# A change to a kernel

A Trainium2 kernel in raw Bass. Each change is traced through the code before it is run; then its result is given, and at the end why.

## The inputs

From the reference program:

~~~python
kernel_name = 'mk_lm_tower_d1_tok_ids1024_r4_4e2a29'
~~~

The reference program's inputs, by name, type and shape:

~~~text
x: int32 [4, 512]
L0_tok_weight: float32 [256, 50257]
L0_tok_bias: float32 [256]
L0_attn_x_r: float32 [1, 1, 256]
L0_attn_x_w: float32 [1, 1, 256]
L0_attn_x_k: float32 [1, 1, 256]
L0_attn_x_v: float32 [1, 1, 256]
L0_attn_x_a: float32 [1, 1, 256]
L0_attn_x_g: float32 [1, 1, 256]
L0_attn_w0: float32 [1, 1, 256]
L0_attn_w1: float32 [256, 64]
L0_attn_w2: float32 [64, 256]
L0_attn_a0: float32 [1, 1, 256]
L0_attn_a1: float32 [256, 64]
L0_attn_a2: float32 [64, 256]
L0_attn_v0: float32 [1, 1, 256]
L0_attn_v1: float32 [256, 32]
L0_attn_v2: float32 [32, 256]
L0_attn_g1: float32 [256, 128]
L0_attn_g2: float32 [128, 256]
L0_attn_k_k: float32 [1, 1, 256]
L0_attn_k_a: float32 [1, 1, 256]
L0_attn_r_k: float32 [4, 64]
L0_attn_Wr: float32 [256, 256]
L0_attn_Wk: float32 [256, 256]
L0_attn_Wv: float32 [256, 256]
L0_attn_Wo: float32 [256, 256]
L0_attn_ln_w: float32 [256]
L0_attn_ln_b: float32 [256]
L0_ffn_w_red: float32 [256, 16]
L0_ffn_wg: float32 [8, 16]
L0_ffn_W1: float32 [8, 256, 512]
L0_ffn_b1: float32 [8, 512]
L0_ffn_W2: float32 [8, 512, 256]
L0_ffn_b2: float32 [8, 256]
~~~

## The kernel

This version passes the check below. Parts that the changes do not touch are left out, as marked.

~~~python
import functools
from contextlib import ExitStack
import concourse.bass as bass
from concourse import mybir
F32 = mybir.dt.float32
U32 = mybir.dt.uint32
ALU = mybir.AluOpType
ACT = mybir.ActivationFunctionType
AX = mybir.AxisListType
B, T, C = 4, 512, 256
H, HS = 4, 64
L = 32
TILES = T // L
CH = 2
SLABS = TILES // CH
BLK = CH * B
NT = BLK * L
UN = CH * H
GR = 2 * H
SL = CH * L
E, HID, G = 8, 512, 16
HC = HID // 128
# ... lines 23 to 38 stand in the diff
          ("before", 128), ("tile_rows", TILES), ("tile_no", SORTED), ("slots", 128), ("row_no", TILES), ("spare_no", SORTED), ("mixes", 2 * len(MIXES)), ("headed", 2 * len(HEADED)), ("r_k_of", H),
          ("ln_rows", 2 * C)]
def routed(step):
    return ROUTE.index(step) + 1
def turns():
    steps = [(step[:step.index(":")], int(step[step.index(":") + 1:])) for step in ORDER]
    least, most = min(ahead for _, ahead in steps), max(ahead for _, ahead in steps)
    for turn in range(-most, SLABS - least):
        for step, ahead in steps:
            if 0 <= turn + ahead < SLABS:
                yield step, turn + ahead
def build(nc, table, tokens, tok_bias, consts, W, w1, w2, a1, a2, v1, v2, g1, g2, w_red, wg, W1, W2, b2, kept, out):
    ctx = ExitStack()
    with ctx:
# ... lines 53 to 59 stand in the diff
            for d in dims:
                n *= d
            flat = arena[:, at[0]:at[0] + n]
            at[0] += n
            assert at[0] <= WORDS, at[0]
            if len(dims) == 1:
                return flat
            names = "abcdef"[:len(dims)]
            return flat.rearrange(f"p ({' '.join(names)}) -> p {' '.join(names)}",
                                  **{k: d for k, d in zip(names[:-1], dims[:-1])})
# ... lines 70 to 77 left out
        less_k_a, less_mean, vmean, less_least, lifted_least = carve(2), carve(CH), carve(UN), carve(1), carve(1)
        ln_w, ln_b = cst["ln_rows"][:, 0:C], cst["ln_rows"][:, C:2 * C]
        stats = carve(CH, 6)
        stats2 = carve(TILES, 6)
        moments, moments2 = carve(CH, 2), carve(TILES, 2)
        stdev, rstd = carve(CH), carve(CH)
# ... lines 84 to 86 left out
        zero_row = carve(C)
# ... lines 88 to 96 stand in the diff
        mix = [carve(2, NT) for _ in range(3)]
# ... lines 98 to 111 stand in the diff
        ysq, yn, z = carve(CH, C), carve(CH, C), carve(CH, C)
        yvar, yrs = carve(UN), carve(UN)
        zT = carve(2, NT)
# ... lines 115 to 121 stand in the diff
        ones_sb, keep_e = carve(128), carve(E * TILES)
# ... lines 123 to 128 stand in the diff
        place_e, place_f, slot_f, first_f = carve(TILES, E), carve(TILES), carve(TILES), carve(TILES)
# ... lines 130 to 141 left out
        ps = ctx.enter_context(nc.psum_tensor("ps", [128, 8, 512], F32))
# ... lines 143 to 154 left out
        def after(engine, name, n, most=None):
            if n > 0:
                engine.wait_ge(s[name], n if most is None else min(n, most))
        def quarter(b):
            return slice(L * b, L * b + L)
        def half(e):
            return slice(HS * e, HS * e + HS)
        def by_group(x):
            return x.rearrange("p (g c t) -> p g c t", g=GR, c=CH)
        def pair(x, h2):
            return x[:, h2 * NT:(h2 + 1) * NT]
        def chunk(x, h2, c):
            return x[:, h2 * NT + c * 128:h2 * NT + (c + 1) * 128]
        def flat(x):
            return x.rearrange("p a b -> p (a b)")
        def per_unit(x):
            return x.rearrange("p c (h i) -> p (c h) i", h=H)
        @block.sync
        def _(sp):
# ... lines 174 to 187 left out
            def keep(i):
                of = kept[1 + i * CH * 128:1 + (i + 1) * CH * 128, :].rearrange("(c p) (w x) -> p c w x", p=128, w=2)
                sp.wait_ge(s["slab_ok"], i + 1)
                sp.dma_start(of[:, :, 1, :], res[:, i * CH:(i + 1) * CH, :]).then_inc(s["res_kept"], 16)
                sp.wait_ge(s["xn2_ok"], i + 1)
                sp.dma_start(of[:, :, 0, :], xn2[:, i * CH:(i + 1) * CH, :]).then_inc(s["xn2_kept"], 16)
# ... lines 194 to 202 stand in the diff
                e = sp.value_load(owner[0:1, q:q + 1], min_val=0, max_val=E - 1)
                sp.dma_start(W1_s[q % WB], W1[bass.ds(e, 1)].rearrange("e p x -> (e p) x")).then_inc(s[f"w1_in{q % WB}"], 16)
            sp.wait_ge(s["owner_u"], 1)
# ... lines 206 to 208 left out
        def _(pool):
# ... lines 210 to 215 left out
                                        ).then_inc(s[f"rows_in{t // CH}" if t < 2 * CH else "rows_in"], 16)
# ... lines 217 to 223 stand in the diff
                    P.tensor_tensor(rows, rows, bias_rows.unsqueeze(1).broadcast_to([128, CH, C]), ALU.add).then_inc(s["res_ok"], 1)
                elif step == "P.lv":
                    pool.wait_ge(s["v_ok"], n)
                    P.tensor_tensor(v2nd, v, v, ALU.subtract).then_inc(s["vd_ok"], 1)
                elif step == "P.vga":
                    pool.wait_ge(s["vg_ok"], n)
                    pool.wait_ge(s["vd_ok"], n)
                    P.tensor_tensor(v2nd, v2nd, vgate, ALU.mult).then_inc(s["vs_ok"], 1)
# ... lines 232 to 241 stand in the diff
                    pool.wait_ge(s["rtv_ok"], n)
# ... lines 243 to 254 stand in the diff
                pool.indirect_dma_start(out=x_s[q % XB].rearrange("p w x -> p (w x)"), out_offset=None, in_=kept[:, :],
                                        in_offset=bass.IndirectOffsetOnAxis(ap=rows_u[:, q:q + 1], axis=0)
# ... lines 257 to 272 left out
        def _(act):
            A = nc.scalar
            A.preload_act_table_set("natural_log_exp_and_others")
# ... lines 276 to 282 stand in the diff
                    act.wait_ge(s["sd1_ok"], n)
                    A.activation(rstd[:, 0:CH], stdev[:, 0:CH], ACT.Exp, scale=-0.5).then_inc(s["rstd1_ok"], 1)
# ... lines 285 to 289 left out
                elif step == "F.xT":
# ... lines 291 to 293 left out
                    act.wait_ge(s["xT_ps"], n)
                    A.copy(xT[:, :, 1:CH + 1, :], ps[:, 0, :].rearrange("p (a c t) -> p a c t", a=2, c=CH)).then_inc(s["xT_ok"], 1)
                elif step == "P.k":
                    act.wait_ge(s["k_ps"], n)
                    A.copy(k, ps[:, 1, :])
                    after(act, "ar_ok", i)
                    for h2 in range(2):
                        last = A.activation(pair(kk, h2), pair(ps[:, 1, :], h2), ACT.Identity, scale=head_of["k_k"][:, h2:h2 + 1])
# ... lines 302 to 335 left out
                elif step == "P.g":
                    act.wait_ge(s["g_ps"], n)
# ... lines 338 to 345 stand in the diff
                elif step == "P.norm":
# ... lines 347 to 352 left out
                elif step == "P.rt":
                    act.wait_ge(s["rt_ps"], n)
                    after(act, "rtv_ok", i)
# ... lines 356 to 377 stand in the diff
                elif step == "O.red":
# ... lines 379 to 382 left out
                elif step == "N.rs":
                    rows = slice(i * CH, (i + 1) * CH)
# ... lines 385 to 407 left out
                elif step == "E.fold" and i == EARLY:
                    act.wait_ge(s["wl_ps"], 1)
                    A.copy(flat(wl), ps[:, 0, 0:2 * E]).then_inc(s["wl_ok"], 1)
                elif step == "O.zT":
                    act.wait_ge(s["zT_ps"], n)
                    A.copy(flat(zT), ps[:, 7, :]).then_inc(s["zT_ok"], 1)
            for step, i in turns():
                emit(step, i)
            act.wait_ge(s["dif_ok"], 1)
            A.activation(ex, ex, ACT.Exp).then_inc(s["exp_ok"], 1)
            A.preload_act_table_set("gelu_and_others")
# ... lines 419 to 436 left out
        def _(dve):
# ... lines 438 to 448 left out
            V.memset(state, 0.0)
# ... lines 450 to 457 stand in the diff
            V.tensor_scalar(less_k_a, head_of["k_a"], -1.0, 1.0, ALU.mult, ALU.add).then_inc(s["zeroed"], 1)
# ... lines 459 to 461 left out
            def mixed(j):
                for p in range(2):
                    last = V.scalar_tensor_tensor(out=mix[j % 3][:, p, :], in0=xx[:, p].rearrange("p b t -> p (b t)"),
                                                  scalar=mixed_by[MIXES[j]][:, p:p + 1],
                                                  in1=xT[:, p, 1:CH + 1, :].rearrange("p c t -> p (c t)"),
# ... lines 467 to 473 stand in the diff
                    V.tensor_tensor(xn, res[:, i * CH:(i + 1) * CH, :], bias_rows.unsqueeze(1).broadcast_to([128, CH, C]), ALU.add).then_inc(s["biased"], 1)
# ... lines 475 to 504 left out
                elif step == "P.key":
# ... lines 506 to 509 left out
                    V.scalar_tensor_tensor(out=bn, in0=kk, scalar=-1.0, in1=iclr, op0=ALU.mult, op1=ALU.mult).then_inc(s["key_ok"], 1)
# ... lines 511 to 520 stand in the diff
                    dve.wait_ge(s["invp_ok"], n)
                    V.tensor_tensor(kP, k, invp, ALU.mult).then_inc(s["kP_ok"], 1)
                elif step == "P.bP":
                    V.tensor_tensor(bP, bn, invp, ALU.mult).then_inc(s["bP_ok"], 1)
                elif step == "P.vc":
                    dve.wait_ge(s["v2_ok"], n)
                    V.reduce_sum(vsum, per_unit(v2nd), axis=AX.X).then_inc(s["vsum_ok"], 1)
# ... lines 528 to 533 stand in the diff
                    V.tensor_tensor(n_b[par], ps[:, 2, :].rearrange("p (u x) -> p u x", u=UN), within, ALU.mult).then_inc(s["nb_ok"], 1)
# ... lines 535 to 541 left out
                elif step == "Q.X0":
                    dve.wait_ge(s["x_ps"], 4 * i + 1)
                    V.tensor_tensor(y_t, ps[:, 4, 0:UN * L].rearrange("p (u t) -> p u t", u=UN),
# ... lines 545 to 551 stand in the diff
                    dve.wait_ge(s["x_ps"], 4 * i + 2)
                    V.tensor_tensor(y_t, ps[:, 4, 0:UN * L].rearrange("p (u t) -> p u t", u=UN),
# ... lines 554 to 560 stand in the diff
                    dve.wait_ge(s["x_ps"], 4 * i + 3)
                    V.tensor_tensor(y_t, ps[:, 4, 0:UN * L].rearrange("p (u t) -> p u t", u=UN),
# ... lines 563 to 569 stand in the diff
                    dve.wait_ge(s["x_ps"], 4 * i + 4)
                    V.tensor_tensor(y_t, ps[:, 4, 0:UN * L].rearrange("p (u t) -> p u t", u=UN),
# ... lines 572 to 578 stand in the diff
                elif step == "Q.S1":
# ... lines 580 to 586 stand in the diff
                    V.reduce_sum(yvar, per_unit(ysq), axis=AX.X).then_inc(s["yvar_ok"], 1)
                elif step == "O.yn":
# ... lines 589 to 591 left out
                elif step == "O.add":
                    dve.wait_ge(s["res_ok"], n)
                    dve.wait_ge(s["o_ps"], n)
                    rows = res[:, i * CH:(i + 1) * CH, :].rearrange("p t c -> p (t c)")
                    V.tensor_tensor(rows, ps[:, 7, :], rows, ALU.add).then_inc(s["slab_ok"], 1)
# ... lines 597 to 636 left out
                elif step == "E.turn" and i == EARLY:
                    dve.wait_ge(s["wginv_ok"], 1)
                    V.tensor_scalar(wgn[0:E, :], wg_sb[0:E, :], wgs[0:E, 2:3], None, ALU.mult).then_inc(s["wgn_ok"], 1)
            for step, i in turns():
                emit(step, i)
            V.tensor_tensor(ex, logits, top[:, :, 0:1].broadcast_to([128, TILES, E]), ALU.subtract).then_inc(s["dif_ok"], 1)
            dve.wait_ge(s["ffn_set"], 2)
            dve.wait_ge(s["tot_ps"], 1)
            V.tensor_tensor_scan(upto_t.rearrange("p e t -> p (e t)"), keep_e, ps[:, 4, 128:256], 0.0, ALU.mult, ALU.add).then_inc(s["route"], 1)
# ... lines 646 to 722 left out
        def _(pe):
# ... lines 724 to 742 left out
            def to_tokens(src, bank):
                for c in range(CH):
# ... lines 745 to 752 stand in the diff
                    after(pe, "lv_ok", i)
# ... lines 754 to 763 left out
                elif step == "P.r":
# ... lines 765 to 768 left out
                    headed(w_sb["r"], mix[1], 2).then_inc(s["r_ps"], 1)
                elif step == "P.v":
# ... lines 771 to 780 stand in the diff
                elif step == "P.lwa":
# ... lines 782 to 825 left out
                elif step == "P.M":
                    pe.wait_ge(s["bP_ok"], n)
                    for hp in range(2):
                        for part, (src, bank) in enumerate(((bP, 2), (kP, 3))):
                            if hp:
                                pe.wait_ge(s["m_half"], 2 * i + part + 1)
                            for c in range(CH):
                                for h in (hp, hp + 2):
# ... lines 834 to 1042 stand in the diff
                    last.then_inc(s["zT_ps"], 1)
                elif step[:3] == "R.T" and i == SLABS - 1:
# ... lines 1045 to 1071 left out
                elif step == "O.out":
                    after(pe, "s_ok0", i + 2, 1 * SLABS)
                    pe.wait_ge(s["zT_ok"], n)
                    by_token(w_sb["o"], zT, 7).then_inc(s["o_ps"], 1)
            for step, i in turns():
                emit(step, i)
            mm = nc.tensor.matmul
            pe.wait_ge(s["onehot_ok"], SLABS)
# ... lines 1080 to 1131 left out
    P = "L0_attn_"
# ... lines 1133 to 1187 left out
~~~

## The check

Each version is built for the chip and then run in the instruction-level simulator with its race detector on. The run must end, and the outputs must be finite and agree with the reference within bounds. A version can fail by a data race, a semaphore race, a deadlock, NaN or inf, wrong values, a read of memory that it has not written, or a refusal by the build. The simulator fills memory that was never written with NaN and refuses most reads of bytes that still belong to an earlier tile.

## Change 1, to the kernel above

~~~diff
--- before.py
+++ after.py
@@ -23,16 +23,23 @@
 FT = 4
 FN = FT * 128
 WB, XB = 3, 4
+DEEP = 3
 ROUTE = """scan_t more start tiles end base passed start2 place place2 place3 place_int slot_int slot base_no of_tile owner owner2 esum score spare""".split()
 SORTED = TILES + E - 1
 DECAY = -0.6065306597126334
 LIFT, LN2 = 20, 0.6931471805599453
 LN_EPS, GN_EPS, KEY_LEAST = 1e-5, 0.00064, 1e-24
-ORDER = """Q.X0:0 F.xn:2 P.norm:1 O.red:-1 R.T0:0 Q.T0:0 P.v:1 R.L0:0 Q.X1:0 P.lv:1 R.T1:0 Q.T1:0 P.lwa:1 R.L1:0 F.xT:2 O.yn:-1 N.st:-2
-Q.X2:0 P.vga:1 R.T2:0 F.xx:2 Q.T2:0 R.L2:0 P.key:1 P.wup:1 Q.W0:0 O.zT:-1 P.lg:1 N.rs:-2 Q.X3:0 R.T3:0 P.cum:1 P.vc:1 N.lm:-2 P.decay:1 N.xn:-2
-R.T6:-1 Q.T3:0 P.rt:1 R.L3:0 Q.A0:0 P.kP:1 P.ar:1 P.tokk:1 P.bP:1 Q.S0:0 R.T4:0 P.k:2 P.M:1 F.stats:3 F.rstd:3 P.q:1 O.out:-1 R.L6:-1 R.L4:0
-Q.W1:0 P.g:1 O.add:-1 R.T5:0 Q.A1:0 P.tokb:1 P.masks:1 Q.S1:0 R.L5:0 O.sq:0 P.r:2 R.T7:-2 R.L7:-2 E.norm:0 E.turn:0 E.fold:0""".split()
+ORDER = """Q.X0:0 F.xn:2 P.norm:1 P.v:1
+Q.T0:0 Q.W0:-1 P.lv:1 O.zT:-2 P.lwa:1
+Q.X1:0 Q.A0:-1 F.xT:2 P.vga:1 F.xx:2
+Q.T1:0 Q.S0:-1 P.key:1 P.wup:1 P.lg:1 O.out:-2
+Q.X2:0 Q.W1:-1 P.cum:1 P.vc:1 P.decay:1 P.rt:1 O.add:-2
+Q.T2:0 Q.A1:-1 P.kP:1 P.ar:1 P.k:2 N.st:-2 N.rs:-2 N.lm:-2 N.xn:-2
+Q.X3:0 Q.S1:-1 O.sq:-1 P.tokk:1 P.bP:1 P.q:1 F.stats:3 F.rstd:3 E.norm:0
+Q.T3:0 O.red:-1 P.M:1 P.g:1 O.yn:-1 P.masks:1 P.tokb:1 E.turn:0 E.fold:0 P.r:2
+R.T0:0 R.L0:0 R.T1:0 R.L1:0 R.T2:0 R.L2:0 R.T3:0 R.L3:0 R.T4:-1 R.L4:-1 R.T5:-1 R.L5:-1 R.T6:-2 R.L6:-2 R.T7:-2 R.L7:-2""".split()
 EARLY = 2
+ROUNDS_X, ROUNDS_T = ["Q.X0", "Q.X1", "Q.X2", "Q.X3"], ["Q.T0", "Q.T1", "Q.T2", "Q.T3"]
 MIXES = ["x_k", "x_r", "x_v", "x_w", "x_a", "x_g"]
 HEADED = ["k_k", "k_a", "a0"]
 CONSTS = [("ident", 128), ("ones_bd", 128), ("tri", B * SL), ("within", 2 * L), ("pairs", L), ("eye", L), ("low", 4 * L), ("iota", E),
@@ -53,7 +60,7 @@
         def sem(name):
             return ctx.enter_context(nc.semaphore(name))
         at = [0]
-        WORDS = 52000
+        WORDS = 53000
         arena = ctx.enter_context(nc.sbuf_tensor("arena", [128, WORDS], F32))
         def carve(*dims):
             n = 1
@@ -88,9 +95,10 @@
         ident = cst["ident"]
         shared = at[0]
         bias_rows = carve(C)
-        w_sb = {k: carve(2, C) for k in "rkvo"}
+        w_sb = {k: carve(2, C) for k in "rkv"}
         w1_sb, a1_sb, v1_sb, g1_sb = carve(2, 64), carve(2, 64), carve(2, 32), carve(2, 128)
         w2_sb, a2_sb, v2_sb, g2_sb = carve(C), carve(C), carve(C), carve(C)
+        w_sb["o"] = carve(2, C)
         xn = carve(CH, C)
         xT = carve(2, CH + 1, B * L)
         xx = carve(2, NT).rearrange("p a (b t) -> p a b t", b=BLK)
@@ -98,14 +106,14 @@
         low_v, low_w, low_a, low_g = carve(NT), carve(NT), carve(NT), carve(NT)
         r, k, kk, ksq, iclr, inv, t1, bn, rk = (carve(GR * SL) for _ in range(9))
         invp, kP, bP = (carve(GR * SL) for _ in range(3))
-        prod = [carve(2, B, SL + 1) for _ in range(2)]
-        ar = [carve(2, CH, B, 2 * L) for _ in range(2)]
+        prod = [carve(2, B, SL + 1) for _ in range(DEEP)]
+        ar = [carve(2, CH, B, 2 * L) for _ in range(DEEP)]
         state = carve(B, 2, HS)
         v, v2nd, vgate, sig_w, gate, rtv = (carve(CH, C) for _ in range(6))
         vsum, rt = carve(UN), carve(UN)
-        vc, gw, qg = ([carve(CH, C) for _ in range(2)] for _ in range(3))
+        vc, gw, qg = ([carve(CH, C) for _ in range(DEEP)] for _ in range(3))
         n_b, m_k = ([carve(UN, 2 * L) for _ in range(2)] for _ in range(2))
-        k_tok, b_tok = ([carve(UN, HS) for _ in range(2)] for _ in range(2))
+        k_tok, b_tok = ([carve(UN, HS) for _ in range(DEEP)] for _ in range(2))
         tu = [carve(2, UN, L) for _ in range(2)]
         y_t = carve(UN, L)
         w_s, sa = carve(C), carve(C)
@@ -115,7 +123,6 @@
         attn_end = at[0]
         xT2 = [carve(2, CH * 128) for _ in range(2)]
         W2_sb = carve(E * HC * C)
-        b2_sb = carve(E * C)
         wred_sb, wl = carve(2 * 128), carve(2, E)
         wg_sb, wgn, wgsq, wgT, wgs = carve(G), carve(G), carve(G), carve(E), carve(3)
         logits, ex, onehot = carve(TILES, E), carve(TILES, E), carve(TILES, E)
@@ -123,6 +130,7 @@
         top, topf = carve(TILES, E), carve(TILES)
         topi = carve(TILES, E).bitcast(U32)
         at[0] = shared
+        b2_sb = carve(E * C)
         esum, score = carve(TILES), carve(TILES)
         upto_t, start_t = carve(E, TILES), carve(E, TILES)
         more, tiles_e, end_e, base_e = carve(E, TILES), carve(E), carve(E), carve(E)
@@ -194,9 +202,12 @@
             keep(0)
             for e in range(E):
                 sp.dma_start(W2_sb[:, e * HC * C:(e + 1) * HC * C], W2[e]).then_inc(s["w2_in"], 16)
+            for i in range(1, SLABS - 1):
+                keep(i)
+            sp.wait_ge(s["m_ps"], SLABS)
+            sp.wait_ge(s["res_ok"], SLABS)
             sp.dma_start(b2_sb, b2[:, :]).then_inc(s["b2_in"], 16)
-            for i in range(1, SLABS):
-                keep(i)
+            keep(SLABS - 1)
             def load_w(q):
                 if q >= WB:
                     sp.wait_ge(s["pre_ok"], q - WB + 1)
@@ -217,7 +228,7 @@
             pool.wait_ge(s["consts_in"], 16)
             pool.wait_ge(s["bias_in"], 16)
             def emit(step, i):
-                n, par = i + 1, i % 2
+                n, par, deep = i + 1, i % 2, i % DEEP
                 if step == "F.stats":
                     pool.wait_ge(s["biased"], n)
                     rows = res[:, i * CH:(i + 1) * CH, :]
@@ -232,10 +243,11 @@
                     pool.wait_ge(s["vs_ok"], n)
                     P.tensor_tensor(v2nd, v2nd, v, ALU.add).then_inc(s["v2_ok"], 1)
                 elif step == "P.g":
-                    P.tensor_tensor(gw[par], gate, ln_w.unsqueeze(1).broadcast_to([128, CH, C]), ALU.mult)
+                    P.tensor_tensor(gw[deep], gate, ln_w.unsqueeze(1).broadcast_to([128, CH, C]), ALU.mult)
                 elif step == "P.vc":
                     pool.wait_ge(s["vmean_ok"], n)
-                    P.tensor_tensor(per_unit(vc[par]), per_unit(v2nd), vmean.unsqueeze(2).broadcast_to([128, UN, HS]), ALU.subtract).then_inc(s["vc_ok"], 1)
+                    after(pool, "s_ps", 2 * i - 4)
+                    P.tensor_tensor(per_unit(vc[deep]), per_unit(v2nd), vmean.unsqueeze(2).broadcast_to([128, UN, HS]), ALU.subtract).then_inc(s["vc_ok"], 1)
                 elif step == "P.q":
                     pool.wait_ge(s["rt_ok"], n)
                     P.tensor_tensor(per_unit(rtv), per_unit(v2nd), rt.unsqueeze(2).broadcast_to([128, UN, HS]), ALU.mult).then_inc(s["rtv_ok"], 1)
@@ -243,12 +255,12 @@
                     P.tensor_tensor(rtv, rtv, ln_b.unsqueeze(1).broadcast_to([128, CH, C]), ALU.add).then_inc(s["rtvb_ok"], 1)
                     pool.wait_ge(s["rtvb_ok"], n)
                     pool.wait_ge(s["g_ok"], n)
-                    P.tensor_tensor(qg[par], rtv, gate, ALU.mult)
+                    P.tensor_tensor(qg[deep], rtv, gate, ALU.mult)
                 elif step == "O.yn":
                     pool.wait_ge(s["yn_ok"], n)
-                    P.tensor_tensor(yn, yn, gw[par], ALU.mult).then_inc(s["yg_ok"], 1)
+                    P.tensor_tensor(yn, yn, gw[deep], ALU.mult).then_inc(s["yg_ok"], 1)
                     pool.wait_ge(s["yg_ok"], n)
-                    P.tensor_tensor(z, yn, qg[par], ALU.add).then_inc(s["z_ok"], 1)
+                    P.tensor_tensor(z, yn, qg[deep], ALU.add).then_inc(s["z_ok"], 1)
             for step, i in turns():
                 emit(step, i)
             def fetch(q):
@@ -276,7 +288,7 @@
             act.wait_ge(s["zeroed"], 2)
             act.wait_ge(s["consts_in"], 16)
             def emit(step, i):
-                n, par = i + 1, i % 2
+                n, par, deep = i + 1, i % 2, i % DEEP
                 if step == "F.rstd":
                     act.wait_ge(s["mom1_ok"], n)
                     A.activation(stdev[:, 0:CH], moments[:, 0:CH, 1], ACT.Ln, bias=eps_ln).then_inc(s["sd1_ok"], 1)
@@ -338,8 +350,9 @@
                     A.copy(flat(gate), ps[:, 0, :]).then_inc(s["g_ok"], 1)
                 elif step == "P.decay":
                     act.wait_ge(s["cum_ps"], n)
+                    after(act, "s_ok1", i - 2)
                     for h2 in range(2):
-                        last = A.activation(prod[par][:, h2, :, 1:SL + 1].rearrange("p b (c t) -> p c b t", c=CH),
+                        last = A.activation(prod[deep][:, h2, :, 1:SL + 1].rearrange("p b (c t) -> p c b t", c=CH),
                                             pair(ps[:, 2, :], h2).rearrange("p (c b t) -> p c b t", c=CH, b=B), ACT.Exp, scale=DECAY)
                     last
                     A.activation(invp, ps[:, 2, :], ACT.Exp, scale=-DECAY).then_inc(s["invp_ok"], 1)
@@ -356,22 +369,24 @@
                     A.copy(rt, ps[:, 1, 0:UN]).then_inc(s["rt_ok"], 1)
                 elif step == "P.tokk":
                     act.wait_ge(s["tokk_ps"], n)
-                    A.copy(flat(k_tok[par]), ps[:, 0, :]).then_inc(s["tokk_ok"], 1)
+                    after(act, "s_ps", 2 * i - 4)
+                    A.copy(flat(k_tok[deep]), ps[:, 0, :]).then_inc(s["tokk_ok"], 1)
                 elif step == "P.tokb":
                     act.wait_ge(s["tokb_ps"], n)
-                    A.copy(flat(b_tok[par]), ps[:, 1, :]).then_inc(s["tokb_ok"], 1)
+                    after(act, "s_ps", 2 * i - 4)
+                    A.copy(flat(b_tok[deep]), ps[:, 1, :]).then_inc(s["tokb_ok"], 1)
                 elif step == "Q.W0":
                     act.wait_ge(s["w_ps"], 2 * i + 1)
-                    A.copy(w_s, ps[:, 4, 0:C]).then_inc(s["w_ok"], 1)
+                    A.copy(w_s, ps[:, 6, C:2 * C]).then_inc(s["w_ok"], 1)
                 elif step == "Q.A0":
                     act.wait_ge(s["sa_ps"], 2 * i + 1)
-                    A.copy(sa, ps[:, 4, C:2 * C]).then_inc(s["sa_ok"], 1)
+                    A.copy(sa, ps[:, 6, C:2 * C]).then_inc(s["sa_ok"], 1)
                 elif step == "Q.W1":
                     act.wait_ge(s["w_ps"], 2 * i + 2)
-                    A.copy(w_s, ps[:, 4, 0:C]).then_inc(s["w_ok"], 1)
+                    A.copy(w_s, ps[:, 6, C:2 * C]).then_inc(s["w_ok"], 1)
                 elif step == "Q.A1":
                     act.wait_ge(s["sa_ps"], 2 * i + 2)
-                    A.copy(sa, ps[:, 4, C:2 * C]).then_inc(s["sa_ok"], 1)
+                    A.copy(sa, ps[:, 6, C:2 * C]).then_inc(s["sa_ok"], 1)
                 elif step == "O.sq":
                     act.wait_ge(s["y_ps"], 2 * i + 2)
                     A.activation(flat(ysq), ps[:, 5, :], ACT.Square).then_inc(s["ysq_ok"], 1)
@@ -450,8 +465,8 @@
             V.memset(xT, 0.0)
             V.memset(low_v[32:33, :], 1.0)
             V.memset(low_w[64:65, :], 1.0)
-            for par in range(2):
-                last = V.memset(prod[par], 1.0)
+            for deep in range(DEEP):
+                last = V.memset(prod[deep], 1.0)
             last.then_inc(s["zeroed"], 1)
             dve.wait_ge(s["zeroed"], 1)
             dve.wait_ge(s["consts_in"], 16)
@@ -467,7 +482,7 @@
                                                   op0=ALU.mult, op1=ALU.add)
                 return last
             def emit(step, i):
-                n, par = i + 1, i % 2
+                n, par, deep = i + 1, i % 2, i % DEEP
                 t_m, u_m = tu[par][:, 0], tu[par][:, 1]
                 if step == "F.stats":
                     dve.wait_ge(*((s["rows_in"], 16 * (TILES - 2 * CH)) if i > 1 else (s[f"rows_in{i}"], 16 * CH)))
@@ -511,10 +526,11 @@
                     dve.wait_ge(s["key_ok"], 3 * i + 2)
                     V.tensor_tensor(rk, r, k, ALU.mult).then_inc(s["rk_ok"], 1)
                 elif step == "P.ar":
+                    after(dve, "y_ps", 2 * i - 4)
                     for part, src in enumerate((kk, r)):
                         for h2 in range(2):
-                            upto = prod[par][:, h2, :, part:SL + part].rearrange("p b (c t) -> p c b t", c=CH)
-                            last = V.tensor_tensor(ar[par][:, h2, :, :, part * L:(part + 1) * L], pair(src, h2).rearrange("p (c b t) -> p c b t", c=CH, b=B),
+                            upto = prod[deep][:, h2, :, part:SL + part].rearrange("p b (c t) -> p c b t", c=CH)
+                            last = V.tensor_tensor(ar[deep][:, h2, :, :, part * L:(part + 1) * L], pair(src, h2).rearrange("p (c b t) -> p c b t", c=CH, b=B),
                                                    upto, ALU.mult)
                     last.then_inc(s["ar_ok"], 1)
                 elif step == "P.kP":
@@ -528,6 +544,7 @@
                     dve.wait_ge(s["vsum_ok"], n)
                     V.tensor_scalar(vmean, vsum, 1.0 / HS, None, ALU.mult).then_inc(s["vmean_ok"], 1)
                 elif step == "P.masks":
+                    after(dve, "y_ps", 2 * i - 2)
                     dve.wait_ge(s["m_ps"], n)
                     within = cst["within"].unsqueeze(1).broadcast_to([128, UN, 2 * L])
                     t_0, u_0 = tu[par][:, 0], tu[par][:, 1]
@@ -545,7 +562,7 @@
                                     cst["low"][:, 0 * L:1 * L].unsqueeze(1).broadcast_to([128, UN, L]), ALU.mult).then_inc(s["x_ok"], 1)
                 elif step == "Q.T0":
                     dve.wait_ge(s["t_ps"], 4 * i + 1)
-                    V.tensor_tensor(flat(t_m), ps[:, 6, 0:UN * L], flat(t_m), ALU.add).then_inc(s["t_ok"], 1)
+                    V.tensor_tensor(flat(t_m), ps[:, 4, C:C + UN * L], flat(t_m), ALU.add).then_inc(s["t_ok"], 1)
                     dve.wait_ge(s["t_ok"], 4 * i + 1)
                     V.transpose(flat(u_m), flat(t_m)).then_inc(s["u_ok"], 1)
                 elif step == "Q.X1":
@@ -554,7 +571,7 @@
                                     cst["low"][:, 1 * L:2 * L].unsqueeze(1).broadcast_to([128, UN, L]), ALU.mult).then_inc(s["x_ok"], 1)
                 elif step == "Q.T1":
                     dve.wait_ge(s["t_ps"], 4 * i + 2)
-                    V.tensor_tensor(flat(t_m), ps[:, 6, 0:UN * L], flat(t_m), ALU.add).then_inc(s["t_ok"], 1)
+                    V.tensor_tensor(flat(t_m), ps[:, 4, C:C + UN * L], flat(t_m), ALU.add).then_inc(s["t_ok"], 1)
                     dve.wait_ge(s["t_ok"], 4 * i + 2)
                     V.transpose(flat(u_m), flat(t_m)).then_inc(s["u_ok"], 1)
                 elif step == "Q.X2":
@@ -563,7 +580,7 @@
                                     cst["low"][:, 2 * L:3 * L].unsqueeze(1).broadcast_to([128, UN, L]), ALU.mult).then_inc(s["x_ok"], 1)
                 elif step == "Q.T2":
                     dve.wait_ge(s["t_ps"], 4 * i + 3)
-                    V.tensor_tensor(flat(t_m), ps[:, 6, 0:UN * L], flat(t_m), ALU.add).then_inc(s["t_ok"], 1)
+                    V.tensor_tensor(flat(t_m), ps[:, 4, C:C + UN * L], flat(t_m), ALU.add).then_inc(s["t_ok"], 1)
                     dve.wait_ge(s["t_ok"], 4 * i + 3)
                     V.transpose(flat(u_m), flat(t_m)).then_inc(s["u_ok"], 1)
                 elif step == "Q.X3":
@@ -572,7 +589,7 @@
                                     cst["low"][:, 3 * L:4 * L].unsqueeze(1).broadcast_to([128, UN, L]), ALU.mult).then_inc(s["x_ok"], 1)
                 elif step == "Q.T3":
                     dve.wait_ge(s["t_ps"], 4 * i + 4)
-                    V.tensor_tensor(flat(t_m), ps[:, 6, 0:UN * L], flat(t_m), ALU.add).then_inc(s["t_ok"], 1)
+                    V.tensor_tensor(flat(t_m), ps[:, 4, C:C + UN * L], flat(t_m), ALU.add).then_inc(s["t_ok"], 1)
                 elif step == "Q.S0":
                     dve.wait_ge(s["s_ps"], 2 * i + 1)
                     V.tensor_tensor(state_by, ps_state, state_by, ALU.add).then_inc(s["s_ok0"], 1)
@@ -580,7 +597,7 @@
                     dve.wait_ge(s["s_ps"], 2 * i + 2)
                     V.tensor_tensor(state_by, ps_state, state_by, ALU.add).then_inc(s["s_sum"], 1)
                     dve.wait_ge(s["s_sum"], n)
-                    whole = prod[par][:, :, :, SL:SL + 1].rearrange("p h b x -> p b h x").broadcast_to([128, B, 2, HS])
+                    whole = prod[deep][:, :, :, SL:SL + 1].rearrange("p h b x -> p b h x").broadcast_to([128, B, 2, HS])
                     V.tensor_tensor(state, state, whole, ALU.mult).then_inc(s["s_ok1"], 1)
                 elif step == "O.red":
                     dve.wait_ge(s["ysq_ok"], n)
@@ -745,8 +762,29 @@
                     for h2 in range(2):
                         last = nc.tensor.transpose(ps[:, bank, c * C + h2 * 128:c * C + (h2 + 1) * 128], chunk(src, h2, c), ident)
                 return last
+            def from_values(i, c, bank, at, part, first):
+                for h in range(H):
+                    for b in range(B):
+                        q = quarter(b)
+                        mul(ps[q, bank, at + h * HS:at + (h + 1) * HS], m_k[i % 2][q, c * H + h, part:part + L], vc[i % DEEP][q, c, half(h)],
+                            start=first and h == 0, stop=False)
+            def from_state(i, c, parity, bank, at, part, ends):
+                for h in (parity, parity + 2):
+                    for b in range(B):
+                        last = mul(ps[quarter(b), bank, at + h * HS:at + (h + 1) * HS], ar[i % DEEP][half(parity), h // 2, c, b, part:part + L],
+                                   state[half(parity), b, h // 2, :], start=False, stop=ends)
+                return last
+            def to_state(i, c, batches, first):
+                for rows, values in ((k_tok[i % DEEP], vc[i % DEEP][:, c, :]), (b_tok[i % DEEP], sa)):
+                    for h in range(H):
+                        for b in batches:
+                            q = quarter(b)
+                            at = b // 2 * 128 + h // 2 * HS
+                            last = mul(ps[half(h % 2), 6 + b % 2, at:at + HS], rows[q, c * H + h, :], values[q, half(h)],
+                                       start=first and values is not sa and h < 2, stop=values is sa)
+                return last
             def emit(step, i):
-                n, par = i + 1, i % 2
+                n, par, deep = i + 1, i % 2, i % DEEP
                 t_m, u_m = tu[par][:, 0], tu[par][:, 1]
                 if step == "F.xT":
                     pe.wait_ge(s["xn_ok"], n)
@@ -771,10 +809,12 @@
                     if i == 0:
                         pe.wait_ge(s["weights_in"], 16 * 10)
                     pe.wait_ge(s["mix_ok"], 6 * i + 3)
+                    after(pe, "u_ok", 4 * i - 3)
                     by_token(w_sb["v"], mix[2], 3).then_inc(s["v_ps"], 1)
                 elif step == "P.lv":
                     if i == EARLY + 2:
                         pe.wait_ge(s["wl_ok"], 1)
+                    after(pe, "g_ok", i)
                     for kt in range(2):
                         last = mul(ps[0:32, 0, 0:NT], v1_sb[:, kt, :], mix[2][:, kt, :], start=kt == 0, stop=kt == 1)
                     last.then_inc(s["lv_ps"], 1)
@@ -834,209 +874,66 @@
                                     for b in range(B):
                                         u = c * H + h
                                         last = mul(ps[quarter(b), bank, u * 2 * L:(u + 1) * 2 * L], chunk(src, h // 2, c)[half(hp), quarter(b)],
-                                                   ar[par][half(hp), h // 2, c, b, :], start=True, stop=True)
+                                                   ar[deep][half(hp), h // 2, c, b, :], start=True, stop=True)
                             if not hp:
                                 last.then_inc(s["m_half"], 1)
                     last.then_inc(s["m_ps"], 1)
-                elif step == "Q.X0":
-                    pe.wait_ge(s["u_ok"], 4 * i + 1)
+                elif step in ROUNDS_X:
+                    pe.wait_ge(s["u_ok"], 4 * i + ROUNDS_X.index(step) + 1)
                     for u in range(UN):
                         for b in range(B):
                             q = quarter(b)
                             last = mul(ps[q, 4, u * L:(u + 1) * L], n_b[par][q, u, 0:L], u_m[q, u, :], start=True, stop=True)
                     last.then_inc(s["x_ps"], 1)
-                elif step == "Q.T0":
-                    pe.wait_ge(s["x_ok"], 4 * i + 1)
+                elif step in ROUNDS_T:
+                    pe.wait_ge(s["x_ok"], 4 * i + ROUNDS_T.index(step) + 1)
                     for u in range(UN):
                         for b in range(B):
                             q = quarter(b)
-                            last = mul(ps[q, 6, u * L:(u + 1) * L], y_t[q, u, :], t_m[q, u, :], start=True, stop=True)
+                            last = mul(ps[q, 4, C + u * L:C + (u + 1) * L], y_t[q, u, :], t_m[q, u, :], start=True, stop=True)
                     last.then_inc(s["t_ps"], 1)
-                elif step == "Q.X1":
-                    pe.wait_ge(s["u_ok"], 4 * i + 2)
-                    for u in range(UN):
-                        for b in range(B):
-                            q = quarter(b)
-                            last = mul(ps[q, 4, u * L:(u + 1) * L], n_b[par][q, u, 0:L], u_m[q, u, :], start=True, stop=True)
-                    last.then_inc(s["x_ps"], 1)
-                elif step == "Q.T1":
-                    pe.wait_ge(s["x_ok"], 4 * i + 2)
-                    for u in range(UN):
-                        for b in range(B):
-                            q = quarter(b)
-                            last = mul(ps[q, 6, u * L:(u + 1) * L], y_t[q, u, :], t_m[q, u, :], start=True, stop=True)
-                    last.then_inc(s["t_ps"], 1)
-                elif step == "Q.X2":
-                    pe.wait_ge(s["u_ok"], 4 * i + 3)
-                    for u in range(UN):
-                        for b in range(B):
-                            q = quarter(b)
-                            last = mul(ps[q, 4, u * L:(u + 1) * L], n_b[par][q, u, 0:L], u_m[q, u, :], start=True, stop=True)
-                    last.then_inc(s["x_ps"], 1)
-                elif step == "Q.T2":
-                    pe.wait_ge(s["x_ok"], 4 * i + 3)
-                    for u in range(UN):
-                        for b in range(B):
-                            q = quarter(b)
-                            last = mul(ps[q, 6, u * L:(u + 1) * L], y_t[q, u, :], t_m[q, u, :], start=True, stop=True)
-                    last.then_inc(s["t_ps"], 1)
-                elif step == "Q.X3":
-                    pe.wait_ge(s["u_ok"], 4 * i + 4)
-                    pe.wait_ge(s["w_ok"], 2 * i + 1)
-                    for u in range(UN):
-                        for b in range(B):
-                            q = quarter(b)
-                            last = mul(ps[q, 4, u * L:(u + 1) * L], n_b[par][q, u, 0:L], u_m[q, u, :], start=True, stop=True)
-                    last.then_inc(s["x_ps"], 1)
-                elif step == "Q.T3":
-                    pe.wait_ge(s["x_ok"], 4 * i + 4)
-                    for u in range(UN):
-                        for b in range(B):
-                            q = quarter(b)
-                            last = mul(ps[q, 6, u * L:(u + 1) * L], y_t[q, u, :], t_m[q, u, :], start=True, stop=True)
-                    last.then_inc(s["t_ps"], 1)
-                elif step == "Q.W0":
-                    pe.wait_ge(s["vc_ok"], n)
-                    for part, bank, at in ((0, 4, 0), (L, 5, 0 * C)):
-                        for h in range(H):
-                            for b in range(B):
-                                q, u = quarter(b), 0 * H + h
-                                mul(ps[q, bank, at + h * HS:at + (h + 1) * HS], m_k[par][q, u, part:part + L], vc[par][q, 0, half(h)],
-                                    start=h == 0 and (part == 0 or 0 == 0), stop=False)
-                    for h in (0, 2):
-                        for b in range(B):
-                            last = mul(ps[quarter(b), 4, half(h)], ar[par][half(0), h // 2, 0, b, 0:L], state[half(0), b, h // 2, :], start=False, stop=True)
-                    last.then_inc(s["w_half"], 1)
-                    for h in (0, 2):
-                        for b in range(B):
-                            last = mul(ps[quarter(b), 5, 0 * C + h * HS:0 * C + (h + 1) * HS], ar[par][half(0), h // 2, 0, b, L:2 * L], state[half(0), b, h // 2, :], start=False, stop=False)
-                    last.then_inc(s["w_half"], 1)
-                    pe.wait_ge(s["w_half"], 4 * i + 1)
-                    for h in (1, 3):
-                        for b in range(B):
-                            last = mul(ps[quarter(b), 4, half(h)], ar[par][half(1), h // 2, 0, b, 0:L], state[half(1), b, h // 2, :], start=False, stop=True)
-                    last.then_inc(s["w_ps"], 1)
-                    pe.wait_ge(s["w_half"], 4 * i + 2)
-                    for h in (1, 3):
-                        for b in range(B):
-                            last = mul(ps[quarter(b), 5, 0 * C + h * HS:0 * C + (h + 1) * HS], ar[par][half(1), h // 2, 0, b, L:2 * L], state[half(1), b, h // 2, :], start=False, stop=False)
-                    last
-                elif step == "Q.A0":
+                elif step in ("Q.W0", "Q.W1"):
+                    c = int(step[3])
+                    if c == 0:
+                        pe.wait_ge(s["vc_ok"], n)
+                        after(pe, "yn_ok", i)
+                    from_values(i, c, 5, c * C, L, c == 0)
+                    if c == 0:
+                        after(pe, "s_ok1", i)
+                    else:
+                        pe.wait_ge(s["s_ok0"], n)
+                    from_values(i, c, 6, C, 0, True)
+                    from_state(i, c, 0, 6, C, 0, True).then_inc(s["w_half"], 1)
+                    from_state(i, c, 0, 5, c * C, L, False).then_inc(s["w_half"], 1)
+                    pe.wait_ge(s["w_half"], 4 * i + 2 * c + 1)
+                    from_state(i, c, 1, 6, C, 0, True).then_inc(s["w_ps"], 1)
+                    pe.wait_ge(s["w_half"], 4 * i + 2 * c + 2)
+                    from_state(i, c, 1, 5, c * C, L, False)
+                elif step in ("Q.A0", "Q.A1"):
+                    c = int(step[3])
                     pe.wait_ge(s["t_ok"], 4 * i + 4)
+                    pe.wait_ge(s["w_ok"], 2 * i + c + 1)
                     for h in range(H):
                         for b in range(B):
                             q = quarter(b)
-                            last = mul(ps[q, 4, C + h * HS:C + (h + 1) * HS], t_m[q, 0 * H + h, :], w_s[q, half(h)], start=True, stop=True)
+                            last = mul(ps[q, 6, C + h * HS:C + (h + 1) * HS], t_m[q, c * H + h, :], w_s[q, half(h)], start=True, stop=True)
                     last.then_inc(s["sa_ps"], 1)
-                    after(pe, "zT_ok", i)
-                    for h in range(H):
-                        for b in (0, 1):
-                            q = quarter(b)
-                            last = mul(ps[half(h % 2), 6 + b % 2, b // 2 * 128 + h // 2 * HS:b // 2 * 128 + (h // 2 + 1) * HS], k_tok[par][q, 0 * H + h, :],
-                                       vc[par][q, 0, half(h)], start=h < 2, stop=False)
-                elif step == "Q.S0":
-                    pe.wait_ge(s["sa_ok"], 2 * i + 1)
-                    for h in range(H):
-                        for b in (0, 1):
-                            q = quarter(b)
-                            last = mul(ps[half(h % 2), 6 + b % 2, b // 2 * 128 + h // 2 * HS:b // 2 * 128 + (h // 2 + 1) * HS], b_tok[par][q, 0 * H + h, :],
-                                       sa[q, half(h)], start=False, stop=True)
-                    last.then_inc(s["s_half"], 1)
-                    for h in range(H // 2):
-                        for b in range(B):
-                            q = quarter(b)
-                            last = mul(ps[q, 5, 0 * C + h * HS:0 * C + (h + 1) * HS], n_b[par][q, 0 * H + h, L:2 * L], sa[q, half(h)],
-                                       start=False, stop=True)
-                    pe.wait_ge(s["s_half"], 2 * i + 1)
-                    for h in range(H):
-                        for b in (2, 3):
-                            q = quarter(b)
-                            last = mul(ps[half(h % 2), 6 + b % 2, b // 2 * 128 + h // 2 * HS:b // 2 * 128 + (h // 2 + 1) * HS], k_tok[par][q, 0 * H + h, :],
-                                       vc[par][q, 0, half(h)], start=False, stop=False)
-                    for h in range(H):
-                        for b in (2, 3):
-                            q = quarter(b)
-                            last = mul(ps[half(h % 2), 6 + b % 2, b // 2 * 128 + h // 2 * HS:b // 2 * 128 + (h // 2 + 1) * HS], b_tok[par][q, 0 * H + h, :],
-                                       sa[q, half(h)], start=False, stop=True)
-                    last.then_inc(s["s_ps"], 1)
-                    for h in range(H // 2, H):
-                        for b in range(B):
-                            q = quarter(b)
-                            last = mul(ps[q, 5, 0 * C + h * HS:0 * C + (h + 1) * HS], n_b[par][q, 0 * H + h, L:2 * L], sa[q, half(h)],
-                                       start=False, stop=True)
-                    last.then_inc(s["y_ps"], 1)
-                elif step == "Q.W1":
-                    for part, bank, at in ((0, 4, 0), (L, 5, 1 * C)):
-                        for h in range(H):
-                            for b in range(B):
-                                q, u = quarter(b), 1 * H + h
-                                mul(ps[q, bank, at + h * HS:at + (h + 1) * HS], m_k[par][q, u, part:part + L], vc[par][q, 1, half(h)],
-                                    start=h == 0 and (part == 0 or 1 == 0), stop=False)
-                    pe.wait_ge(s["s_ok0"], n)
-                    for h in (0, 2):
-                        for b in range(B):
-                            last = mul(ps[quarter(b), 4, half(h)], ar[par][half(0), h // 2, 1, b, 0:L], state[half(0), b, h // 2, :], start=False, stop=True)
-                    last.then_inc(s["w_half"], 1)
-                    for h in (0, 2):
-                        for b in range(B):
-                            last = mul(ps[quarter(b), 5, 1 * C + h * HS:1 * C + (h + 1) * HS], ar[par][half(0), h // 2, 1, b, L:2 * L], state[half(0), b, h // 2, :], start=False, stop=False)
-                    last.then_inc(s["w_half"], 1)
-                    pe.wait_ge(s["w_half"], 4 * i + 3)
-                    for h in (1, 3):
-                        for b in range(B):
-                            last = mul(ps[quarter(b), 4, half(h)], ar[par][half(1), h // 2, 1, b, 0:L], state[half(1), b, h // 2, :], start=False, stop=True)
-                    last.then_inc(s["w_ps"], 1)
-                    pe.wait_ge(s["w_half"], 4 * i + 4)
-                    for h in (1, 3):
-                        for b in range(B):
-                            last = mul(ps[quarter(b), 5, 1 * C + h * HS:1 * C + (h + 1) * HS], ar[par][half(1), h // 2, 1, b, L:2 * L], state[half(1), b, h // 2, :], start=False, stop=False)
-                    last
-                elif step == "Q.A1":
-                    pe.wait_ge(s["w_ok"], 2 * i + 2)
+                elif step in ("Q.S0", "Q.S1"):
+                    c = int(step[3])
+                    after(pe, "zT_ok" if c == 0 else "slab_ok", i)
+                    pe.wait_ge(s["sa_ok"], 2 * i + c + 1)
+                    to_state(i, c, (0, 1), True).then_inc(s["s_half"], 1)
                     for h in range(H):
                         for b in range(B):
                             q = quarter(b)
-                            last = mul(ps[q, 4, C + h * HS:C + (h + 1) * HS], t_m[q, 1 * H + h, :], w_s[q, half(h)], start=True, stop=True)
-                    last.then_inc(s["sa_ps"], 1)
-                    after(pe, "slab_ok", i)
-                    for h in range(H):
-                        for b in (0, 1):
-                            q = quarter(b)
-                            last = mul(ps[half(h % 2), 6 + b % 2, b // 2 * 128 + h // 2 * HS:b // 2 * 128 + (h // 2 + 1) * HS], k_tok[par][q, 1 * H + h, :],
-                                       vc[par][q, 1, half(h)], start=h < 2, stop=False)
-                elif step == "Q.S1":
-                    pe.wait_ge(s["sa_ok"], 2 * i + 2)
-                    for h in range(H):
-                        for b in (0, 1):
-                            q = quarter(b)
-                            last = mul(ps[half(h % 2), 6 + b % 2, b // 2 * 128 + h // 2 * HS:b // 2 * 128 + (h // 2 + 1) * HS], b_tok[par][q, 1 * H + h, :],
-                                       sa[q, half(h)], start=False, stop=True)
-                    last.then_inc(s["s_half"], 1)
-                    for h in range(H // 2):
-                        for b in range(B):
-                            q = quarter(b)
-                            last = mul(ps[q, 5, 1 * C + h * HS:1 * C + (h + 1) * HS], n_b[par][q, 1 * H + h, L:2 * L], sa[q, half(h)],
-                                       start=False, stop=True)
-                    pe.wait_ge(s["s_half"], 2 * i + 2)
-                    for h in range(H):
-                        for b in (2, 3):
-                            q = quarter(b)
-                            last = mul(ps[half(h % 2), 6 + b % 2, b // 2 * 128 + h // 2 * HS:b // 2 * 128 + (h // 2 + 1) * HS], k_tok[par][q, 1 * H + h, :],
-                                       vc[par][q, 1, half(h)], start=False, stop=False)
-                    for h in range(H):
-                        for b in (2, 3):
-                            q = quarter(b)
-                            last = mul(ps[half(h % 2), 6 + b % 2, b // 2 * 128 + h // 2 * HS:b // 2 * 128 + (h // 2 + 1) * HS], b_tok[par][q, 1 * H + h, :],
-                                       sa[q, half(h)], start=False, stop=True)
-                    last.then_inc(s["s_ps"], 1)
-                    for h in range(H // 2, H):
-                        for b in range(B):
-                            q = quarter(b)
-                            last = mul(ps[q, 5, 1 * C + h * HS:1 * C + (h + 1) * HS], n_b[par][q, 1 * H + h, L:2 * L], sa[q, half(h)],
+                            last = mul(ps[q, 5, c * C + h * HS:c * C + (h + 1) * HS], n_b[par][q, c * H + h, L:2 * L], sa[q, half(h)],
                                        start=False, stop=True)
                     last.then_inc(s["y_ps"], 1)
+                    pe.wait_ge(s["s_half"], 2 * i + c + 1)
+                    to_state(i, c, (2, 3), False).then_inc(s["s_ps"], 1)
                 elif step == "O.zT":
                     pe.wait_ge(s["z_ok"], n)
+                    pe.wait_ge(s["s_ok1"], n)
                     for p in range(2):
                         for c in range(CH):
                             last = nc.tensor.transpose(ps[:, 7, p * NT + c * 128:p * NT + (c + 1) * 128], z[:, c, p * 128:(p + 1) * 128], ident)
~~~

### Trace

1. Hunks in order.
- DEEP = 3, a new ORDER, and the ROUNDS lists. Q.W/A/S move to slab -1, and O.zT/out/add and N.* to slab -2.
- WORDS goes from 52000 to 53000.
- w_sb["o"] is carved later. prod, ar, vc, gw, qg, k_tok and b_tok get three slots.
- b2_sb overlays `shared`, and its DMA waits on m_ps and res_ok.
- Pool: deep indices, and an s_ps wait for vc.
- ACT: waits on s_ok1 and s_ps. w_s and sa are read from bank 6, columns 256:512.
- DVE: y_ps waits in P.ar and P.masks. T is read from bank 4's right half.
- PE: u_ok and g_ok waits in P.v and P.lv. The Q steps are rewritten with helpers, and O.zT gains an s_ok1 wait.

2. Turns. SLABS = 16/2 = 8 and ahead runs from -2 to 3, so turns run -3..9. At turn 0, P steps treat slab 1 and P.k treats slab 2. At turn 8, Q.W/A/S treat slab 7. At turn 9, O.zT/out/add and N treat slab 7. R.T7:-2 is also at turn 9, after N.xn. The counts are complete.

3. Space. prod +520, ar +1024, vc/gw/qg +1536, k_tok/b_tok +1024 give 4104 words. b2_sb leaves the tail (-2048), so the net is +2056. The arena is 53000*4 = 212000 B against about 208 KiB, so about 800 B are left. The old fill level is in omitted lines, so `assert at[0] <= WORDS` cannot be evaluated. The arena itself fits if no other large SBUF tensor exists.

4. b2_sb overlay: 8*256 = 2048 words. It covers bias_rows 256, r/k/v 1536, w1 128 and a1 128, which is exactly 2048. `m_ps` 8 follows PE's last use of those weights (P.r, P.k, P.v and P.lwa of slab 7 all precede P.M of slab 7). `res_ok` 8 follows Pool's bias add, which itself waits on DVE's biased. The weight o lies beyond. SP then runs keep(7), which b2 does not depend on. No clobber here.

5. Triple slots. For slab i the slot was last used by i-3, whose S1 brings s_ps to 2(i-2) = 2i-4, matching vc, k_tok and b_tok. ar waits y_ps 2i-4, which is right. prod waits s_ok1 i-2, meaning slab i-3 is scaled. For slab 3: s_ps >= 2 and s_ok1 >= 1. These counts agree.

6. tu, n_b and m_k stay at two slots. P.masks of slab t+1 runs at the end of turn t and waits y_ps 2(t+1)-2 = 2t, which is S1 of slab t-1. A1 and the y matmuls read before that. Q.X/T of slab t uses the other parity. Nothing overlaps.

7. Bank 4: T writes after x_ok, so DVE has read X. X1 waits u_ok 4i+2, after T0 is read. X0 of the next slab waits for that slab's masks, which follow DVE's T3. The bank is never touched by two engines at once.

8. Bank 6: W0 waits s_ok1 i and W1 waits s_ok0 n before `from_values(i, c, 6, C, 0, True)`. A waits w_ok and S waits sa_ok, so the ACT reads are over. Bits: W's start clears the bank per quadrant while the state group is already read. to_state starts at h<2 for b 0,1 and later adds at column 128 with bits clear. Only bank 5 is written between its halves. Row tiles: b=2,3 wait on s_half, and odd heads wait on w_half. The sums stay whole.

9. Bank 7: at turn t, zT of slab t-2 waits s_ok1 t-1. S0 of slab t-1 waits zT_ok t-1. O.out of slab t-2 waits s_ok0 min(t,8), which S0 of slab t-1 has just given. S1 waits slab_ok t-1, given by O.add in row 5. At turn 9 the wait is 8, already met. No cycle. Bank 5 at W0 is guarded by yn_ok i.

10. Banks 0 and 3: P.v waits u_ok 4i-3, the previous masks. P.lv waits g_ok i. P.g and R.* on PE are left out, so their bank waits are not visible.

11. gate: ACT overwrites it for slab 1 at turn 0 while Pool may still form gw and qg of slab 0. Pool's v2_ok for slab 1 follows them. DVE's P.vc waits on that, kP comes later on DVE, and P.tokk on PE precedes P.g if it waits for kP. That chain survives since tokk still precedes P.g.

12. The same chain matters for k, a single buffer. The writer is ACT P.k: `act.wait_ge(s["k_ps"], n)`, then `A.copy(k, ps[:, 1, :])`, with `after(act, "ar_ok", i)` only after that copy. The reader is DVE P.kP: `V.tensor_tensor(kP, k, invp, ALU.mult)`. In the old ORDER the sequence was P.kP:1 P.ar:1 P.tokk:1 P.bP:1 ... P.k:2. Both PE and ACT passed tokk (ACT by tokk_ps, a transpose of kP that has to follow kP_ok) before k's overwrite. In the new ORDER P.k:2 is in row 6, while P.tokk:1 is in row 7.

13. Does another edge replace it? Take turn 0, with ACT writing k of slab 2 and DVE reading k of slab 1.
- ACT's predecessors are decay (cum_ps), rt (rt_ps, after rk, which DVE issues before kP) and, from turn 1 on, Q.A1.
- PE's predecessors are Q.T2 (x_ok from Q.X2) and Q.A1 (t_ok of an older slab, w_ok).
- The mix for slab 2 comes from F.xx in row 3.
- All of these DVE events precede kP in row 6. ar_ok would cover kP, since DVE issues ar after kP, but it is waited for only after the copy, protecting kk.

In the printed lines nothing orders `A.copy(k)` after kP. PE's P.k waits are in the omitted lines. A bank 1 guard there would naturally be rt_ok, which does not imply kP either.

14. r is different: P.r is in row 8 after P.M on PE, which waits bP_ok, and bP follows ar on DVE. kk is held by ar_ok. invp's next write follows a cum_ps that needs next-turn DVE mixes, after bP. Only k lost its edge.

15. Weighing: the bank moves, slot counts and b2 overlay close. Space and the E/R bank waits rest on unseen lines. The strongest fault is the write of k by ACT against DVE's read in P.kP, first possible at turn 0 or as early as turn -1 (slab 1 against slab 0). It is not certain, because PE's P.k may carry a stronger wait. The forecast is a data race on k, reported by the detector.

Verdict before the run: it fails with a data race (chance of passing: 42 in 100).

### Result

The version failed with a data race.

~~~text
RaceCondition: Single-core race (core 0)
WRITE(arena) without proper synchronization with prior op READ(arena) which is DVE instruction #56, but this WRITE is only synchronized with DVE instructions through #53.
Prior Instruction I-1783 : DVE TensorTensor wait:S[invp_ok]>=1 out=[dt.float32@arena_set+19601:[[53000, 128], [1, 512]]] in=[dt.float32@arena_set+14993:[[53000, 128], [1, 512]], dt.float32@arena_set+19089:[[53000, 128], [1, 512]]] op=AluOpType.mult  update:S[kP_ok]++1
Current Instruction I-935 : ACT TensorCopy wait:S[k_ps]>=2 out=[dt.float32@arena_set+14993:[[53000, 128], [1, 512]]] in=[dt.float32@ps_set+512:[[4096, 128], [1, 512]]] 
~~~

## Trying a fix

Steps 12 and 13 found it. At 14993 lies `k`: DVE #56, `P.kP` of slab 0 (`invp_ok` 1), reads it, while ACT's copy for slab 1 (`k_ps` 2) is ordered only behind DVE #53. Raising the existing `ar_ok` wait above the copy covers that read.

~~~diff
--- before.py
+++ after.py
@@ -308,6 +308,6 @@
                 elif step == "P.k":
                     act.wait_ge(s["k_ps"], n)
+                    after(act, "ar_ok", i)
                     A.copy(k, ps[:, 1, :])
-                    after(act, "ar_ok", i)
                     for h2 in range(2):
                         last = A.activation(pair(kk, h2), pair(ps[:, 1, :], h2), ACT.Identity, scale=head_of["k_k"][:, h2:h2 + 1])
~~~

`P.ar` of slab i-1 follows its `P.kP` on DVE, so `ar_ok` at i puts both reads before the copy. ACT already had this wait inside `P.k`, after an engine instruction, and both DVE steps stand before `P.k:2`; no new cycle or space arises. The risk is a second fault hidden by the early stop: bank waits in left-out lines, the later slabs, or the carve total. Chance of passing: 66 in 100.

The patched version passed the check.

The run confirms that ordering the copy behind `ar_ok` closes the race, and the check found no second fault behind it; the patched version was not run on a chip. The patch cures the fault with no new semaphore. It gives up the overlap of the `k` copy with `P.ar`, which does not read `k`: a wait on `kP_ok` before the copy would order it behind the read too. So would `P.tokk:1` before `P.k:2`, if the left-out wait of its transposes covers `kP_ok`.

## Why change 1 failed

The deciding rule comes from the Trainium skill's overview: the engines run independently, and only semaphores order them. Before the change, ORDER put P.tokk:1 ahead of P.k:2. The transposes of the finished kP (their wait is left out, so likely) thus came ahead of the overwrite. The change puts P.k:2 ahead of P.tokk:1, and the `ar_ok` wait in P.k stands after the copy. A chip could overwrite `k` before DVE has read it; whether it would on a given run is not known.

The trace in hindsight. Steps 12 and 13 decided it, and step 15's "as early as turn -1 (slab 1 against slab 0)" is what the message shows. Two slips do not bear on the verdict. Step 1 says that N.* move to slab -2, but the old ORDER already had them at -2. Step 2 names only P.k as treating slab 2 at turn 0, while P.r:2 does so too.

Step 14's "needs next-turn DVE mixes, after bP" rests on left-out lines. The printed guard for invp is `pe.wait_ge(s["bP_ok"], n)` in P.M, ahead of the next P.cum on PE. Steps 10 and 11 also rest on left-out lines, and step 13's rt_ok guard for bank 1 was a guess.

The failing run settles the doubt in step 15: PE's P.k carried no wait that covered kP. The build went through, so the space doubt of step 3 is closed too. The patched version passed with every PE line unchanged, so the check found no fault in the bank waits that step 10 could not see.

To carry over. When a step order shared by several engines is rearranged, list the readers of each buffer that is written again and find what orders its next overwrite behind them. A wait placed after the copy, or an order that came only through a step now moved later, does not protect it.
